# Residual moved into the convolution's PSUM accumulation, with the input transform split into inner and outer parts and the buffers and engine schedules rearranged

A Trainium2 kernel in raw Bass, reviewed for correctness before it was run.

## The reference

~~~python
import numpy as np
import jax
import jax.numpy as jnp
def _softmax(x, axis=-1):
    return jax.nn.softmax(x, axis=axis)
def _gelu(x):
    return jax.nn.gelu(x, approximate=True)
def _silu(x):
    return jax.nn.silu(x)
def _sigmoid(x):
    return jax.nn.sigmoid(x)
def _layernorm(x, axis=-1, eps=1e-05):
    m = jnp.mean(x, axis=axis, keepdims=True)
    v = jnp.var(x, axis=axis, keepdims=True)
    return (x - m) / jnp.sqrt(v + eps)
def _scatter_add(tgt, idx, src, axis=0):
    return tgt.at[idx].add(src)
def _segment_sum(src, seg, n):
    return jax.ops.segment_sum(src, seg, n)
kernel_name = 'mk_conv_seq_d1_conv_nchw256_r4_f70084'
def setup_inputs(seed: int=0):
    np.random.seed(seed)
    _w = jnp.asarray
    def _rec_inputs():
        import jax
        import jax.numpy as jnp
        _gk = jax.random.key(seed)
        x = -0.0002091 + 1 * jax.random.normal(jax.random.fold_in(_gk, 1), (32, 64, 56, 56), jnp.float32)
        return x
    x = _rec_inputs()
    def _L0_conv_setup():
        import jax, jax.numpy as jnp
        import numpy as np
        EPS = 1e-05
        def _conv3x3(x, w, stride=1):
            return jax.lax.conv_general_dilated(x, w, window_strides=(stride, stride), padding=((1, 1), (1, 1)), dimension_numbers=('NCHW', 'OIHW', 'NCHW'))
        def _bn(x, gamma, beta, mean, var):
            inv = gamma * jax.lax.rsqrt(var + EPS)
            return x * inv[None, :, None, None] + (beta - mean * inv)[None, :, None, None]
        key = jax.random.key(seed)
        ks = jax.random.split(key, 11)
        N, C, H, W = (32, 64, 56, 56)
        x = jax.random.normal(ks[0], (N, C, H, W), dtype=jnp.float32)
        fan = C * 9
        w1 = jax.random.normal(ks[1], (C, C, 3, 3), dtype=jnp.float32) / np.sqrt(fan)
        w2 = jax.random.normal(ks[2], (C, C, 3, 3), dtype=jnp.float32) / np.sqrt(fan)
        g1 = jax.random.uniform(ks[3], (C,), dtype=jnp.float32, minval=0.5, maxval=1.5)
        b1 = jax.random.normal(ks[4], (C,), dtype=jnp.float32) * 0.1
        m1 = jax.random.normal(ks[5], (C,), dtype=jnp.float32) * 0.1
        v1 = jax.random.uniform(ks[6], (C,), dtype=jnp.float32, minval=0.5, maxval=1.5)
        g2 = jax.random.uniform(ks[7], (C,), dtype=jnp.float32, minval=0.5, maxval=1.5)
        b2 = jax.random.normal(ks[8], (C,), dtype=jnp.float32) * 0.1
        m2 = jax.random.normal(ks[9], (C,), dtype=jnp.float32) * 0.1
        v2 = jax.random.uniform(ks[10], (C,), dtype=jnp.float32, minval=0.5, maxval=1.5)
        return {'x': x, 'w1': w1, 'g1': g1, 'b1': b1, 'm1': m1, 'v1': v1, 'w2': w2, 'g2': g2, 'b2': b2, 'm2': m2, 'v2': v2}
    _L0_conv_all = _L0_conv_setup()
    _L0_conv_in = {k: v for k, v in _L0_conv_all.items() if k in ('w1', 'g1', 'b1', 'm1', 'v1', 'w2', 'g2', 'b2', 'm2', 'v2')}
    del _L0_conv_all
    return {'x': x, 'L0_conv_w1': _L0_conv_in['w1'], 'L0_conv_g1': _L0_conv_in['g1'], 'L0_conv_b1': _L0_conv_in['b1'], 'L0_conv_m1': _L0_conv_in['m1'], 'L0_conv_v1': _L0_conv_in['v1'], 'L0_conv_w2': _L0_conv_in['w2'], 'L0_conv_g2': _L0_conv_in['g2'], 'L0_conv_b2': _L0_conv_in['b2'], 'L0_conv_m2': _L0_conv_in['m2'], 'L0_conv_v2': _L0_conv_in['v2']}
def reference(x, L0_conv_w1, L0_conv_g1, L0_conv_b1, L0_conv_m1, L0_conv_v1, L0_conv_w2, L0_conv_g2, L0_conv_b2, L0_conv_m2, L0_conv_v2):
    import jax
    import jax.numpy as jnp
    def _L0_conv_ref(x, w1, g1, b1, m1, v1, w2, g2, b2, m2, v2):
        import jax, jax.numpy as jnp
        import numpy as np
        EPS = 1e-05
        def _conv3x3(x, w, stride=1):
            return jax.lax.conv_general_dilated(x, w, window_strides=(stride, stride), padding=((1, 1), (1, 1)), dimension_numbers=('NCHW', 'OIHW', 'NCHW'))
        def _bn(x, gamma, beta, mean, var):
            inv = gamma * jax.lax.rsqrt(var + EPS)
            return x * inv[None, :, None, None] + (beta - mean * inv)[None, :, None, None]
        identity = x
        out = jax.nn.relu(_bn(_conv3x3(x, w1, stride=1), g1, b1, m1, v1))
        out = _bn(_conv3x3(out, w2, stride=1), g2, b2, m2, v2)
        return jax.nn.relu(out + identity)
    def _gn(v, G=32, eps=1e-05):
        B_, C_, H_, W_ = v.shape
        g = v.reshape(B_, G, C_ // G, H_, W_)
        m = jnp.mean(g, axis=(2, 3, 4), keepdims=True)
        s = jnp.var(g, axis=(2, 3, 4), keepdims=True)
        return ((g - m) / jnp.sqrt(s + eps)).reshape(v.shape)
    def _ln_c(v, eps=1e-06):
        m = jnp.mean(v, axis=1, keepdims=True)
        s = jnp.var(v, axis=1, keepdims=True)
        return (v - m) / jnp.sqrt(s + eps)
    def _ln_t(v, eps=1e-05):
        m = jnp.mean(v, axis=-1, keepdims=True)
        s = jnp.var(v, axis=-1, keepdims=True)
        return (v - m) / jnp.sqrt(s + eps)
    def _to_tokens(v):
        B_, C_, H_, W_ = v.shape
        return v.reshape(B_, C_, H_ * W_).transpose(0, 2, 1)
    def _from_tokens(t, like):
        B_, C_, H_, W_ = like.shape
        return t.transpose(0, 2, 1).reshape(B_, C_, H_, W_)
    x = _L0_conv_ref(x, L0_conv_w1, L0_conv_g1, L0_conv_b1, L0_conv_m1, L0_conv_v1, L0_conv_w2, L0_conv_g2, L0_conv_b2, L0_conv_m2, L0_conv_v2)
    return x
_drawn_inputs = setup_inputs
def setup_inputs(seed=0):
    import zlib
    import numpy as np
    out = dict(_drawn_inputs(seed))
    spreads = {}
    factors = {}
    for name, (base, spread) in spreads.items():
        noise = np.random.default_rng([zlib.crc32(name.encode()), seed]).standard_normal(out[name].shape)
        drawn = base * np.exp(spread * noise) if base else spread * noise
        out[name] = jnp.asarray(drawn.astype(out[name].dtype))
    for name, factor in factors.items():
        out[name] = (out[name] * factor).astype(out[name].dtype)
    return out
~~~

## The kernel before

This version passed the check below.

~~~python
from contextlib import ExitStack
import concourse.bass as bass
from concourse import mybir
F32 = mybir.dt.float32
F32R = mybir.dt.float32r
ALU = mybir.AluOpType
ACT = mybir.ActivationFunctionType
EPS = 1e-5
XBUFS = 4
OUTER = {1: {0: 0, 3: 1}, 2: {3: 0, 0: 1}}
INNER = {1: 0, 2: 1}
EVEN, ODD, SUM_T1, SUM_T2 = range(4)
def residual_block(nc, x, w1, w2, gammas, variances, by_channel, out):
    N, C, H, W = x.shape
    P = 2 * C
    NQ = H // 2
    NP = NQ + 1
    WQ = W // 2
    TAPS = 9
    assert P == 128 and N % 4 == 0
    HALF1 = ((0, (NP + 1) // 2), ((NP + 1) // 2, NP))
    HALF2 = ((0, NQ // 2), (NQ // 2, NQ))
    XPART = ((0, HALF1[0][1]), (HALF1[0][1], NQ))
    MAXN = HALF1[0][1] * WQ
    HPLANE = NP * (WQ + 1) + 1
    with ExitStack() as ctx:
        def sb(name, shape, dt=F32):
            return ctx.enter_context(nc.sbuf_tensor(name, shape, dt))
        def sem(name):
            return ctx.enter_context(nc.semaphore(name))
        x_sb = sb("x_sb", [P, XBUFS, NQ, W + 2])
        t_x = sb("t_x", [P, 4, NQ, WQ])
        x_hi = sb("x_hi", [P, 2, 4, NQ + 2, WQ], F32R)
        x_lo = sb("x_lo", [P, 2, 4, NQ + 2, WQ], F32R)
        hidden = sb("hidden", [P, 2 * (HPLANE + 1)])
        t_inner = sb("t_inner", [P, 2, 2, NP, WQ])
        t_outer = sb("t_outer", [P, 2, NP, WQ])
        h_hi = sb("h_hi", [P, 2, 2, NP, WQ], F32R)
        h_lo = sb("h_lo", [P, 2, 2, NP, WQ], F32R)
        z = sb("z", [P, 2, 2, MAXN])
        out_sb = sb("out_sb", [P, 2, NQ // 2, W])
        w_raw = {1: sb("w1_raw", [P, 3, 3, C]), 2: sb("w2_raw", [P, 3, 3, C])}
        gam = sb("gam", [P, 2 * C + 2])
        var = sb("var", [P, 2 * C + 2])
        inv = sb("inv", [P, 2 * C + 2])
        tmp = sb("tmp", [P, 2 * C + 2])
        bn_cols = sb("bn_cols", [P, 4, 2])
        bias = sb("bias", [P, 2])
        g_t = {1: sb("g1_t", [P, 4, 3, C]), 2: sb("g2_t", [P, 4, 3, C])}
        g_sum = {1: sb("g1_sum", [P, 3, C]), 2: sb("g2_sum", [P, 3, C])}
        wmat = {1: sb("w1_mat", [P, 4, 2, P]), 2: sb("w2_mat", [P, 4, 2, P])}
        w_hi = {1: sb("w1_hi", [P, 4, 2, P], F32R), 2: sb("w2_hi", [P, 4, 2, P], F32R)}
        w_lo = {1: sb("w1_lo", [P, 4, 2, P], F32R), 2: sb("w2_lo", [P, 4, 2, P], F32R)}
        psum = ctx.enter_context(nc.psum_tensor("psum", [P, 2, 4, 512], F32))
        x_in = [sem(f"x_in{i}") for i in range(XBUFS)]
        w_in = {1: sem("w1_in"), 2: sem("w2_in")}
        bn_in = sem("bn_in")
        zeroed = sem("zeroed")
        bits_set = sem("bits_set")
        bn_step = sem("bn_step")
        std_ready = sem("std_ready")
        bn_ready = sem("bn_ready")
        w_ready = {1: sem("w1_ready"), 2: sem("w2_ready")}
        prep = {1: sem("prep1"), 2: sem("prep2")}
        tx_ready = sem("tx_ready")
        xhi_ready = sem("xhi_ready")
        xlo_ready = sem("xlo_ready")
        th_ready = sem("th_ready")
        hhi_ready = sem("hhi_ready")
        hlo_ready = sem("hlo_ready")
        inner = {1: sem("inner1"), 2: sem("inner2")}
        z_ready = {1: sem("z1_ready"), 2: sem("z2_ready")}
        res_ready = sem("res_ready")
        joined = {1: sem("joined1"), 2: sem("joined2")}
        outer = {1: sem("outer1"), 2: sem("outer2")}
        hidden_ready = sem("hidden_ready")
        out_ready = sem("out_ready")
        stored = [sem("stored_a"), sem("stored_b")]
        x_rows = x.rearrange("n c (j p) w -> n p c j w", p=2)
        out_rows = out.rearrange("n c (j p) w -> n p c j w", p=2)
        hid_data = hidden[:, 0:2 * (HPLANE + 1)].rearrange("p (s r) -> p s r", s=2)[:, :, 0:NP * (WQ + 1)] \
            .rearrange("p s (r c) -> p s r c", c=WQ + 1)
        hid_cols = hidden[:, 0:2 * HPLANE].rearrange("p (s r) -> p s r", s=2)[:, :, 0:NP * (WQ + 1)] \
            .rearrange("p s (r c) -> p s r c", c=WQ + 1)
        def wait(eng, semaphore, value):
            if isinstance(value, int) and value <= 0:
                return
            eng.wait_ge(semaphore, value)
        def run(eng, step):
            for s in (-1, 0, 1):
                step(s, s % 4)
            with eng.Fori(0, (N - 4) // 4) as turn:
                for k in range(4):
                    step(turn * 4 + (2 + k), (2 + k) % 4)
            for s in range(N - 2, N + 2):
                step(s, s % 4)
        def there_is(s, image):
            return not isinstance(s, int) or 0 <= image < N
        X_BLOCKS = ((0, 0, 1, 0), (0, 1, 0, 0), (0, 1, 1, 1), (1, 0, 0, 1), (1, 0, 1, 2), (1, 1, 0, 2))
        HID_BLOCKS = ((0, 0, 0, 1), (0, 0, 1, 0), (0, 1, 0, 0), (1, 0, 1, 2), (1, 1, 0, 2), (1, 1, 1, 1))
        def prepare_weights(eng, conv, blocks):
            done = [0]
            def after(ins):
                done[0] += 1
                ins.then_inc(prep[conv], 1)
                eng.wait_ge(prep[conv], done[0])
            w, g, total, mat = w_raw[conv], g_t[conv], g_sum[conv], wmat[conv]
            after(eng.memset(mat[:], 0.0))
            eng.wait_ge(w_in[conv], 32)
            eng.wait_ge(bn_ready, 1)
            c0 = (conv - 1) * C
            scale = inv[:, c0:c0 + C].unsqueeze(1).broadcast_to((P, TAPS, C))
            flat = w[:].rearrange("p a b c -> p (a b) c")
            after(eng.tensor_tensor(flat, flat, scale, ALU.mult))
            after(eng.tensor_tensor(total[:], w[:, :, 0, :], w[:, :, 2, :], ALU.add))
            after(eng.tensor_tensor(g[:, 1], total[:], w[:, :, 1, :], ALU.add))
            after(eng.tensor_tensor(g[:, 2], total[:], w[:, :, 1, :], ALU.subtract))
            after(eng.tensor_scalar(g[:, 1:3], g[:, 1:3], 0.5, None, ALU.mult))
            after(eng.tensor_copy(g[:, 0], w[:, :, 0, :]))
            after(eng.tensor_scalar(g[:, 3], w[:, :, 2, :], -1.0, None, ALU.mult))
            for far, ki, mo, kh in blocks:
                half = slice(ki * C, ki * C + C)
                after(eng.tensor_copy(mat[half, :, far, mo * C:mo * C + C], g[half, :, kh, :]))
            after(eng.tensor_copy(w_hi[conv][:], mat[:]))
            eng.tensor_tensor(w_lo[conv][:], mat[:], w_hi[conv][:].bitcast(F32),
                              ALU.subtract).then_inc(w_ready[conv], 1)
        def before_conv2(n):
            return (2, n - 1) if isinstance(n, int) and n == N - 1 else (1, n + 1)
        def load(eng, n, k):
            wait(eng, res_ready, 2 * (n - XBUFS) + 2)
            for parity in range(2):
                eng.dma_start(x_sb[parity * C:parity * C + C, k, :, 1:W + 1],
                              x_rows[n, parity]).then_inc(x_in[k], 16)
        block = ctx.enter_context(nc.Block())
        @block.sync
        def _(sp):
            def store(n, half):
                j0, j1 = HALF2[half]
                wait(sp, out_ready, 2 * n + half + 1)
                for parity in range(2):
                    sp.dma_start(out_rows[n, parity][:, j0:j1, :],
                                 out_sb[parity * C:parity * C + C, half]).then_inc(stored[half], 16)
            sp.dma_start(gam[:, 0:2 * C], gammas.partition_broadcast(P)).then_inc(bn_in, 16)
            sp.dma_start(var[:, 0:2 * C], variances.partition_broadcast(P)).then_inc(bn_in, 16)
            for parity in range(2):
                half = slice(parity * C, parity * C + C)
                sp.dma_start(bn_cols[half], by_channel).then_inc(bn_in, 16)
                sp.dma_start(w_raw[1][half], w1).then_inc(w_in[1], 16)
            for parity in range(2):
                sp.dma_start(w_raw[2][parity * C:parity * C + C], w2).then_inc(w_in[2], 16)
            def step(s, k):
                if not isinstance(s, int) or s + 2 < N:
                    load(sp, s + 2, (k + 2) % XBUFS)
                if there_is(s, s - 2):
                    store(s - 2, 0)
                    store(s - 2, 1)
            run(sp, step)
            for half in range(2):
                sp.wait_ge(stored[half], 32 * N)
        @block.gpsimd
        def _(pool):
            for t in (x_hi, x_lo):
                for b in range(2):
                    for row in (0, NQ + 1):
                        nc.gpsimd.memset(t[:, b, :, row, :].bitcast(F32), 0.0).then_inc(zeroed, 1)
            prepare_weights(pool, 2, HID_BLOCKS)
            def residual(n, k, half):
                j0, j1 = HALF2[half]
                pool.wait_ge(z_ready[2], 2 * n + half + 1)
                both = z[:, half, :, 0:(j1 - j0) * WQ].rearrange("p s (j q) -> p s j q", q=WQ)
                nc.gpsimd.tensor_tensor(both, both,
                                        x_sb[:, k, j0:j1, 1:W + 1].rearrange("p j (q s) -> p s j q", s=2),
                                        ALU.add).then_inc(res_ready, 1)
            def step(s, k):
                if there_is(s, s - 1):
                    residual(s - 1, (k + 3) % XBUFS, 0)
                    residual(s - 1, (k + 3) % XBUFS, 1)
            run(pool, step)
        @block.vector
        def _(dve):
            nc.vector.memset(x_sb[:, :, :, 0:1], 0.0)
            nc.vector.memset(x_sb[:, :, :, W + 1:W + 2], 0.0)
            nc.vector.memset(hidden[:], 0.0).then_inc(zeroed, 1)
            done = [0]
            def after(ins):
                done[0] += 1
                ins.then_inc(bn_step, 1)
                dve.wait_ge(bn_step, done[0])
            dve.wait_ge(bn_in, 16 * 4)
            nc.vector.tensor_copy(gam[:, 2 * C:], bn_cols[:, 0, :])
            after(nc.vector.tensor_copy(var[:, 2 * C:], bn_cols[:, 1, :]))
            after(nc.vector.tensor_scalar(var[:], var[:], EPS, None, ALU.add))
            dve.wait_ge(std_ready, 1)
            after(nc.vector.reciprocal(inv[:], inv[:]))
            after(nc.vector.tensor_tensor(tmp[:], inv[:], inv[:], ALU.mult))
            after(nc.vector.tensor_tensor(tmp[:], tmp[:], var[:], ALU.mult))
            after(nc.vector.tensor_scalar(tmp[:], tmp[:], -0.5, 1.5, ALU.mult, ALU.add))
            after(nc.vector.tensor_tensor(inv[:], inv[:], tmp[:], ALU.mult))
            after(nc.vector.tensor_tensor(inv[:], inv[:], gam[:], ALU.mult))
            after(nc.vector.tensor_tensor(bias[:], bn_cols[:, 3, :], inv[:, 2 * C:2 * C + 2], ALU.mult))
            nc.vector.tensor_tensor(bias[:], bn_cols[:, 2, :], bias[:], ALU.subtract).then_inc(bn_ready, 1)
            prepare_weights(dve, 1, X_BLOCKS)
            def transform_x(n, k, part):
                j0, j1 = XPART[part]
                rows = x_sb[:, k, j0:j1, :]
                if part == 0:
                    dve.wait_ge(x_in[k], (n - k) * (32 // XBUFS) + 32)
                wait(dve, xlo_ready, 2 * (n - 1) + part + 1)
                nc.vector.tensor_tensor(t_x[:, 0:2, j0:j1, :].rearrange("p s j q -> p j q s"),
                                        rows[:, :, 0:W].rearrange("p j (q s) -> p j q s", s=2),
                                        rows[:, :, 2:W + 2].rearrange("p j (q s) -> p j q s", s=2),
                                        ALU.subtract)
                even = rows[:, :, 1:W + 1].rearrange("p j (q s) -> p j q s", s=2)[:, :, :, 0]
                odd = rows[:, :, 1:W + 1].rearrange("p j (q s) -> p j q s", s=2)[:, :, :, 1]
                nc.vector.tensor_tensor(t_x[:, 2, j0:j1, :], even, odd, ALU.add)
                nc.vector.tensor_tensor(t_x[:, 3, j0:j1, :], odd, even, ALU.subtract).then_inc(tx_ready, 1)
            def split_x(n, b, part):
                j0, j1 = XPART[part]
                dve.wait_ge(xhi_ready, 2 * n + part + 1)
                nc.vector.tensor_tensor(x_lo[:, b, :, j0 + 1:j1 + 1, :].rearrange("p s j q -> p s (j q)"),
                                        t_x[:, :, j0:j1, :].rearrange("p s j q -> p s (j q)"),
                                        x_hi[:, b, :, j0 + 1:j1 + 1, :].rearrange("p s j q -> p s (j q)")
                                        .bitcast(F32), ALU.subtract).then_inc(xlo_ready, 1)
            def join(conv, n, half, before):
                r0, r1 = (HALF1, HALF2)[conv - 1][half]
                width = (r1 - r0) * WQ
                dve.wait_ge(z_ready[1] if conv == 1 else res_ready, 2 * n + half + 1)
                dve.wait_ge(inner[conv], 2 * (2 * n + half) + 2)
                wait(dve, *((hidden_ready if before[0] == 1 else out_ready), 2 * before[1] + half + 1))
                t1 = psum[:, half, SUM_T1, 0:width].unsqueeze(1).broadcast_to((P, 2, width))
                nc.vector.tensor_tensor(psum[:, half, EVEN:ODD + 1, 0:width], t1, z[:, half, :, 0:width],
                                        ALU.add).then_inc(joined[conv], 1)
            def transform_hidden(n, b, half):
                k0, k1 = HALF1[half]
                dve.wait_ge(hidden_ready, 2 * n + half + 1)
                wait(dve, hlo_ready, 2 * (n - 1) + half + 1)
                cols = hid_cols[:, :, k0:k1, :]
                nc.vector.tensor_tensor(t_outer[:, :, k0:k1, :], cols[:, :, :, 0:WQ], cols[:, :, :, 1:WQ + 1],
                                        ALU.subtract)
                even = hid_data[:, 0, k0:k1, 0:WQ]
                odd = hid_data[:, 1, k0:k1, 0:WQ]
                wait(dve, inner[2], 4 * (n - 1))
                nc.vector.tensor_tensor(t_inner[:, b, 0, k0:k1, :], even, odd, ALU.add)
                nc.vector.tensor_tensor(t_inner[:, b, 1, k0:k1, :], odd, even, ALU.subtract) \
                    .then_inc(th_ready, 1)
            def split_hidden(n, b, half):
                k0, k1 = HALF1[half]
                dve.wait_ge(hhi_ready, 2 * n + half + 1)
                nc.vector.tensor_tensor(h_lo[:, b, :, k0:k1, :].rearrange("p s k q -> p s (k q)"),
                                        t_outer[:, :, k0:k1, :].rearrange("p s k q -> p s (k q)"),
                                        h_hi[:, b, :, k0:k1, :].rearrange("p s k q -> p s (k q)")
                                        .bitcast(F32), ALU.subtract).then_inc(hlo_ready, 1)
            def step(s, k):
                ahead, now, last = there_is(s, s + 1), there_is(s, s), there_is(s, s - 1)
                if ahead:
                    transform_x(s + 1, (k + 1) % XBUFS, 0)
                if last:
                    split_hidden(s - 1, (k + 1) % 2, 0)
                if there_is(s, s - 2):
                    join(2, s - 2, 1, before_conv2(s - 2))
                if last:
                    transform_hidden(s - 1, (k + 1) % 2, 1)
                if now:
                    join(1, s, 0, (2, s - 2))
                if last:
                    split_hidden(s - 1, (k + 1) % 2, 1)
                if ahead:
                    transform_x(s + 1, (k + 1) % XBUFS, 1)
                    split_x(s + 1, (k + 1) % 2, 0)
                if now:
                    join(1, s, 1, (2, s - 2))
                if ahead:
                    split_x(s + 1, (k + 1) % 2, 1)
                if last:
                    join(2, s - 1, 0, before_conv2(s - 1))
                if now:
                    transform_hidden(s, k % 2, 0)
            run(dve, step)
        @block.scalar
        def _(act):
            load(act, 0, 0)
            act.wait_ge(bn_step, 2)
            nc.scalar.activation(inv[:], var[:], ACT.Sqrt).then_inc(std_ready, 1)
            def high_x(n, b, part):
                j0, j1 = XPART[part]
                act.wait_ge(tx_ready, 2 * n + part + 1)
                wait(act, outer[1], 2 * (n - 1))
                nc.scalar.activation(x_hi[:, b, :, j0 + 1:j1 + 1, :].rearrange("p s j q -> p s (j q)"),
                                     t_x[:, :, j0:j1, :].rearrange("p s j q -> p s (j q)"),
                                     ACT.Copy).then_inc(xhi_ready, 1)
            def high_hidden(n, b, half):
                k0, k1 = HALF1[half]
                act.wait_ge(th_ready, 2 * n + half + 1)
                wait(act, outer[2], 2 * (n - 1))
                nc.scalar.activation(h_hi[:, b, :, k0:k1, :].rearrange("p s k q -> p s (k q)"),
                                     t_outer[:, :, k0:k1, :].rearrange("p s k q -> p s (k q)"),
                                     ACT.Copy).then_inc(hhi_ready, 1)
            def copy_sum(conv, n, half):
                r0, r1 = (HALF1, HALF2)[conv - 1][half]
                width = (r1 - r0) * WQ
                act.wait_ge(inner[conv], 2 * (2 * n + half) + 1)
                t2 = psum[:, half, SUM_T2, 0:width]
                nc.scalar.activation(z[:, half, 0, 0:width], t2, ACT.Identity, bias=bias[:, conv - 1:conv])
                nc.scalar.activation(z[:, half, 1, 0:width], t2, ACT.Identity, bias=bias[:, conv - 1:conv],
                                     scale=-1.0).then_inc(z_ready[conv], 1)
            def relu_hidden(n, half):
                k0, k1 = HALF1[half]
                act.wait_ge(outer[1], 2 * n + half + 1)
                wait(act, th_ready, 2 * (n - 1) + half + 1)
                src = psum[:, half, EVEN:ODD + 1, 0:(k1 - k0) * WQ].rearrange("p s (r q) -> p s r q", q=WQ)
                if half == 0:
                    nc.scalar.activation(hid_data[0:C, :, 0, 0:WQ], src[0:C, :, 0, :], ACT.Relu)
                    nc.scalar.activation(hid_data[:, :, 1:k1, 0:WQ], src[:, :, 1:, :], ACT.Relu) \
                        .then_inc(hidden_ready, 1)
                else:
                    end = k1 - k0 - 1
                    nc.scalar.activation(hid_data[C:P, :, NP - 1, 0:WQ], src[C:P, :, end, :], ACT.Relu)
                    nc.scalar.activation(hid_data[:, :, k0:NP - 1, 0:WQ], src[:, :, 0:end, :], ACT.Relu) \
                        .then_inc(hidden_ready, 1)
            def relu_out(n, half):
                j0, j1 = HALF2[half]
                act.wait_ge(outer[2], 2 * n + half + 1)
                wait(act, stored[half], 32 * n)
                nc.scalar.activation(
                    out_sb[:, half].rearrange("p j (q s) -> p s j q", s=2),
                    psum[:, half, EVEN:ODD + 1, 0:(j1 - j0) * WQ].rearrange("p s (j q) -> p s j q", q=WQ),
                    ACT.Relu).then_inc(out_ready, 1)
            def step(s, k):
                ahead, now, last = there_is(s, s + 1), there_is(s, s), there_is(s, s - 1)
                if last:
                    relu_hidden(s - 1, 1)
                    high_hidden(s - 1, (k + 1) % 2, 0)
                if ahead:
                    high_x(s + 1, (k + 1) % 2, 0)
                if now:
                    if isinstance(s, int) and s == 0:
                        act.wait_ge(bn_ready, 1)
                        act.wait_ge(zeroed, 9)
                    copy_sum(1, s, 0)
                if there_is(s, s - 2):
                    relu_out(s - 2, 0)
                if last:
                    high_hidden(s - 1, (k + 1) % 2, 1)
                if now:
                    copy_sum(1, s, 1)
                if there_is(s, s - 2):
                    relu_out(s - 2, 1)
                if ahead:
                    high_x(s + 1, (k + 1) % 2, 1)
                if last:
                    copy_sum(2, s - 1, 0)
                if now:
                    relu_hidden(s, 0)
                if last:
                    copy_sum(2, s - 1, 1)
            run(act, step)
        @block.tensor
        def _(pe):
            THREE_PASSES = {1: ((x_hi, w_hi[1]), (x_lo, w_hi[1]), (x_hi, w_lo[1])),
                            2: ((h_hi, w_hi[2]), (h_lo, w_hi[2]), (h_hi, w_lo[2]))}
            def sum_products(conv, b, half, i, place, bank, passes, onto):
                r0, r1 = (HALF1, HALF2)[conv - 1][half]
                width = (r1 - r0) * WQ
                todo = [(far, t, w) for far in range(2) for t, w in passes]
                for at, (far, t, w) in enumerate(todo):
                    moving = t[:, b, place, r0 + far:r1 + far, :].rearrange("p r q -> p (r q)")
                    ins = nc.tensor.matmul(psum[:, half, bank, 0:width], w[:, i, far, :], moving,
                                           start=not onto and at == 0, stop=at == len(todo) - 1,
                                           skip_group_check=onto)
                return ins
            def inner_products(conv, n, b, half, before):
                wait(pe, joined[before[0]], 2 * before[1] + half + 1)
                for i, bank in ((2, SUM_T2), (1, SUM_T1)):
                    if conv == 1:
                        place, passes = 2 + INNER[i], THREE_PASSES[1]
                    else:
                        place, passes = INNER[i], ((t_inner, wmat[2]),)
                    sum_products(conv, b, half, i, place, bank, passes, False).then_inc(inner[conv], 1)
            def outer_products(conv, n, b, half):
                pe.wait_ge(joined[conv], 2 * n + half + 1)
                for i, bank in ((0, EVEN), (3, ODD)):
                    ins = sum_products(conv, b, half, i, OUTER[conv][i], bank, THREE_PASSES[conv], True)
                ins.then_inc(outer[conv], 1)
            pe.wait_ge(zeroed, 9)
            for half in range(2):
                for bank in (EVEN, ODD):
                    nc.tensor.matmul(psum[:, half, bank, 0:MAXN], hidden[:, 0:P], hidden[:, 0:MAXN],
                                     start=True, stop=True).then_inc(bits_set, 1)
            pe.wait_ge(w_ready[1], 1)
            def step(s, k):
                now, last, store = there_is(s, s), there_is(s, s - 1), there_is(s, s - 2)
                for half in range(2):
                    if now:
                        pe.wait_ge(xlo_ready, 2 * s + half + 1)
                        inner_products(1, s, k % 2, half, (2, s - 2))
                    if store:
                        pe.wait_ge(hlo_ready, 2 * (s - 2) + half + 1)
                        outer_products(2, s - 2, k % 2, half)
                if isinstance(s, int) and s == 1:
                    pe.wait_ge(w_ready[2], 1)
                for half in range(2):
                    if last:
                        pe.wait_ge(th_ready, 2 * (s - 1) + half + 1)
                        inner_products(2, s - 1, (k + 1) % 2, half, before_conv2(s - 1))
                    if now:
                        outer_products(1, s, k % 2, half)
            run(pe, step)
def kernel(**inputs):
    import numpy as np
    import concourse.bacc as bacc
    from concourse.bass_utils import run_bass_kernel_spmd
    def both(name):
        return [np.asarray(inputs[f"L0_conv_{name}{layer}"]) for layer in (1, 2)]
    arrays = {"x": np.ascontiguousarray(inputs["x"])}
    for layer in (1, 2):
        arrays[f"w{layer}"] = np.ascontiguousarray(np.transpose(inputs[f"L0_conv_w{layer}"], (1, 2, 3, 0)))
    arrays["gammas"] = np.concatenate(both("g"))
    arrays["variances"] = np.concatenate(both("v"))
    by_channel = np.stack([np.stack(both(name), axis=-1) for name in "gvbm"], axis=1)
    arrays["by_channel"] = np.ascontiguousarray(by_channel)
    nc = bacc.Bacc("TRN2", target_bir_lowering=False, num_devices=1)
    given = {name: nc.dram_tensor(f"{name}_dram", a.shape, mybir.dt.from_np(a.dtype), kind="ExternalInput").ap()
             for name, a in arrays.items()}
    out = nc.dram_tensor("out_dram", arrays["x"].shape, F32, kind="ExternalOutput").ap()
    residual_block(nc, given["x"], given["w1"], given["w2"], given["gammas"], given["variances"],
                   given["by_channel"], out)
    result = run_bass_kernel_spmd(nc, [{f"{name}_dram": a for name, a in arrays.items()}], core_ids=[0])
    return result.results[0]["out_dram"]
~~~

## The change

The residual add leaves GpSimd. ScalarE seeds the two inner-product banks of the second convolution with 0.5·(even+odd) and 0.5·(even−odd) of the input, and the matmuls accumulate onto those seeds, so the existing join restores even and odd columns. The seeds come from the inner transform of x, now kept four images deep in `x_inner`, so `x_sb` needs only two buffers and is freed once both transforms have read it. The x transform is reorganised into whole-image inner and outer parts with their own semaphores. `t_inner` becomes a single buffer, and the VectorE and ScalarE steps are reordered to match.

~~~diff
--- before.py
+++ after.py
@@ -5,9 +5,10 @@
 F32R = mybir.dt.float32r
 ALU = mybir.AluOpType
 ACT = mybir.ActivationFunctionType
 EPS = 1e-5
-XBUFS = 4
+XBUFS = 2
+TBUFS = 4
 OUTER = {1: {0: 0, 3: 1}, 2: {3: 0, 0: 1}}
 INNER = {1: 0, 2: 1}
 EVEN, ODD, SUM_T1, SUM_T2 = range(4)
 def residual_block(nc, x, w1, w2, gammas, variances, by_channel, out):
@@ -19,22 +20,22 @@
     TAPS = 9
     assert P == 128 and N % 4 == 0
     HALF1 = ((0, (NP + 1) // 2), ((NP + 1) // 2, NP))
     HALF2 = ((0, NQ // 2), (NQ // 2, NQ))
-    XPART = ((0, HALF1[0][1]), (HALF1[0][1], NQ))
     MAXN = HALF1[0][1] * WQ
     HPLANE = NP * (WQ + 1) + 1
     with ExitStack() as ctx:
         def sb(name, shape, dt=F32):
             return ctx.enter_context(nc.sbuf_tensor(name, shape, dt))
         def sem(name):
             return ctx.enter_context(nc.semaphore(name))
         x_sb = sb("x_sb", [P, XBUFS, NQ, W + 2])
-        t_x = sb("t_x", [P, 4, NQ, WQ])
+        x_outer = sb("x_outer", [P, 2, NQ, WQ])
+        x_inner = sb("x_inner", [P, TBUFS, 2, NQ, WQ])
         x_hi = sb("x_hi", [P, 2, 4, NQ + 2, WQ], F32R)
         x_lo = sb("x_lo", [P, 2, 4, NQ + 2, WQ], F32R)
         hidden = sb("hidden", [P, 2 * (HPLANE + 1)])
-        t_inner = sb("t_inner", [P, 2, 2, NP, WQ])
+        t_inner = sb("t_inner", [P, 2, NP, WQ])
         t_outer = sb("t_outer", [P, 2, NP, WQ])
         h_hi = sb("h_hi", [P, 2, 2, NP, WQ], F32R)
         h_lo = sb("h_lo", [P, 2, 2, NP, WQ], F32R)
         z = sb("z", [P, 2, 2, MAXN])
@@ -61,11 +62,11 @@
         std_ready = sem("std_ready")
         bn_ready = sem("bn_ready")
         w_ready = {1: sem("w1_ready"), 2: sem("w2_ready")}
         prep = {1: sem("prep1"), 2: sem("prep2")}
-        tx_ready = sem("tx_ready")
-        xhi_ready = sem("xhi_ready")
-        xlo_ready = sem("xlo_ready")
+        tx_ready = {"inner": sem("tx_inner"), "outer": sem("tx_outer")}
+        xhi_ready = {"inner": sem("xhi_inner"), "outer": sem("xhi_outer")}
+        xlo_ready = {"inner": sem("xlo_inner"), "outer": sem("xlo_outer")}
         th_ready = sem("th_ready")
         hhi_ready = sem("hhi_ready")
         hlo_ready = sem("hlo_ready")
         inner = {1: sem("inner1"), 2: sem("inner2")}
@@ -123,15 +124,20 @@
                 after(eng.tensor_copy(mat[half, :, far, mo * C:mo * C + C], g[half, :, kh, :]))
             after(eng.tensor_copy(w_hi[conv][:], mat[:]))
             eng.tensor_tensor(w_lo[conv][:], mat[:], w_hi[conv][:].bitcast(F32),
                               ALU.subtract).then_inc(w_ready[conv], 1)
+        def x_full(which, k):
+            full, places = (x_outer[:], slice(0, 2)) if which == "outer" else (x_inner[:, k], slice(2, 4))
+            return full.rearrange("p s j q -> p s (j q)"), places
+        def x_part(t, k, places):
+            return t[:, k % 2, places, 1:NQ + 1, :].rearrange("p s j q -> p s (j q)")
         def before_conv2(n):
             return (2, n - 1) if isinstance(n, int) and n == N - 1 else (1, n + 1)
         def load(eng, n, k):
-            wait(eng, res_ready, 2 * (n - XBUFS) + 2)
+            wait(eng, tx_ready["outer"], n - XBUFS + 1)
             for parity in range(2):
-                eng.dma_start(x_sb[parity * C:parity * C + C, k, :, 1:W + 1],
-                              x_rows[n, parity]).then_inc(x_in[k], 16)
+                eng.dma_start(x_sb[parity * C:parity * C + C, k % XBUFS, :, 1:W + 1],
+                              x_rows[n, parity]).then_inc(x_in[k % XBUFS], 16)
         block = ctx.enter_context(nc.Block())
         @block.sync
         def _(sp):
             def store(n, half):
@@ -149,9 +155,9 @@
             for parity in range(2):
                 sp.dma_start(w_raw[2][parity * C:parity * C + C], w2).then_inc(w_in[2], 16)
             def step(s, k):
                 if not isinstance(s, int) or s + 2 < N:
-                    load(sp, s + 2, (k + 2) % XBUFS)
+                    load(sp, s + 2, k + 2)
                 if there_is(s, s - 2):
                     store(s - 2, 0)
                     store(s - 2, 1)
             run(sp, step)
@@ -163,20 +169,8 @@
                 for b in range(2):
                     for row in (0, NQ + 1):
                         nc.gpsimd.memset(t[:, b, :, row, :].bitcast(F32), 0.0).then_inc(zeroed, 1)
             prepare_weights(pool, 2, HID_BLOCKS)
-            def residual(n, k, half):
-                j0, j1 = HALF2[half]
-                pool.wait_ge(z_ready[2], 2 * n + half + 1)
-                both = z[:, half, :, 0:(j1 - j0) * WQ].rearrange("p s (j q) -> p s j q", q=WQ)
-                nc.gpsimd.tensor_tensor(both, both,
-                                        x_sb[:, k, j0:j1, 1:W + 1].rearrange("p j (q s) -> p s j q", s=2),
-                                        ALU.add).then_inc(res_ready, 1)
-            def step(s, k):
-                if there_is(s, s - 1):
-                    residual(s - 1, (k + 3) % XBUFS, 0)
-                    residual(s - 1, (k + 3) % XBUFS, 1)
-            run(pool, step)
         @block.vector
         def _(dve):
             nc.vector.memset(x_sb[:, :, :, 0:1], 0.0)
             nc.vector.memset(x_sb[:, :, :, W + 1:W + 2], 0.0)
@@ -199,50 +193,49 @@
             after(nc.vector.tensor_tensor(inv[:], inv[:], gam[:], ALU.mult))
             after(nc.vector.tensor_tensor(bias[:], bn_cols[:, 3, :], inv[:, 2 * C:2 * C + 2], ALU.mult))
             nc.vector.tensor_tensor(bias[:], bn_cols[:, 2, :], bias[:], ALU.subtract).then_inc(bn_ready, 1)
             prepare_weights(dve, 1, X_BLOCKS)
-            def transform_x(n, k, part):
-                j0, j1 = XPART[part]
-                rows = x_sb[:, k, j0:j1, :]
-                if part == 0:
-                    dve.wait_ge(x_in[k], (n - k) * (32 // XBUFS) + 32)
-                wait(dve, xlo_ready, 2 * (n - 1) + part + 1)
-                nc.vector.tensor_tensor(t_x[:, 0:2, j0:j1, :].rearrange("p s j q -> p j q s"),
+            def inner_x(n, k):
+                dve.wait_ge(x_in[k % XBUFS], (n - k % XBUFS) * (32 // XBUFS) + 32)
+                wait(dve, res_ready, 2 * (n - TBUFS) + 2)
+                cols = x_sb[:, k % XBUFS, :, 1:W + 1].rearrange("p j (q s) -> p j q s", s=2)
+                even, odd = cols[:, :, :, 0], cols[:, :, :, 1]
+                nc.vector.tensor_tensor(x_inner[:, k, 0], even, odd, ALU.add)
+                nc.vector.tensor_tensor(x_inner[:, k, 1], odd, even, ALU.subtract).then_inc(tx_ready["inner"], 1)
+            def outer_x(n, k):
+                wait(dve, xlo_ready["outer"], n)
+                rows = x_sb[:, k % XBUFS]
+                nc.vector.tensor_tensor(x_outer[:].rearrange("p s j q -> p j q s"),
                                         rows[:, :, 0:W].rearrange("p j (q s) -> p j q s", s=2),
                                         rows[:, :, 2:W + 2].rearrange("p j (q s) -> p j q s", s=2),
-                                        ALU.subtract)
-                even = rows[:, :, 1:W + 1].rearrange("p j (q s) -> p j q s", s=2)[:, :, :, 0]
-                odd = rows[:, :, 1:W + 1].rearrange("p j (q s) -> p j q s", s=2)[:, :, :, 1]
-                nc.vector.tensor_tensor(t_x[:, 2, j0:j1, :], even, odd, ALU.add)
-                nc.vector.tensor_tensor(t_x[:, 3, j0:j1, :], odd, even, ALU.subtract).then_inc(tx_ready, 1)
-            def split_x(n, b, part):
-                j0, j1 = XPART[part]
-                dve.wait_ge(xhi_ready, 2 * n + part + 1)
-                nc.vector.tensor_tensor(x_lo[:, b, :, j0 + 1:j1 + 1, :].rearrange("p s j q -> p s (j q)"),
-                                        t_x[:, :, j0:j1, :].rearrange("p s j q -> p s (j q)"),
-                                        x_hi[:, b, :, j0 + 1:j1 + 1, :].rearrange("p s j q -> p s (j q)")
-                                        .bitcast(F32), ALU.subtract).then_inc(xlo_ready, 1)
+                                        ALU.subtract).then_inc(tx_ready["outer"], 1)
+            def split_x(which, n, k):
+                full, places = x_full(which, k)
+                dve.wait_ge(xhi_ready[which], n + 1)
+                nc.vector.tensor_tensor(x_part(x_lo, k, places), full,
+                                        x_part(x_hi, k, places).bitcast(F32),
+                                        ALU.subtract).then_inc(xlo_ready[which], 1)
             def join(conv, n, half, before):
                 r0, r1 = (HALF1, HALF2)[conv - 1][half]
                 width = (r1 - r0) * WQ
-                dve.wait_ge(z_ready[1] if conv == 1 else res_ready, 2 * n + half + 1)
+                dve.wait_ge(z_ready[conv], 2 * n + half + 1)
                 dve.wait_ge(inner[conv], 2 * (2 * n + half) + 2)
                 wait(dve, *((hidden_ready if before[0] == 1 else out_ready), 2 * before[1] + half + 1))
                 t1 = psum[:, half, SUM_T1, 0:width].unsqueeze(1).broadcast_to((P, 2, width))
                 nc.vector.tensor_tensor(psum[:, half, EVEN:ODD + 1, 0:width], t1, z[:, half, :, 0:width],
                                         ALU.add).then_inc(joined[conv], 1)
-            def transform_hidden(n, b, half):
+            def transform_hidden(n, half):
                 k0, k1 = HALF1[half]
                 dve.wait_ge(hidden_ready, 2 * n + half + 1)
                 wait(dve, hlo_ready, 2 * (n - 1) + half + 1)
                 cols = hid_cols[:, :, k0:k1, :]
                 nc.vector.tensor_tensor(t_outer[:, :, k0:k1, :], cols[:, :, :, 0:WQ], cols[:, :, :, 1:WQ + 1],
                                         ALU.subtract)
                 even = hid_data[:, 0, k0:k1, 0:WQ]
                 odd = hid_data[:, 1, k0:k1, 0:WQ]
-                wait(dve, inner[2], 4 * (n - 1))
-                nc.vector.tensor_tensor(t_inner[:, b, 0, k0:k1, :], even, odd, ALU.add)
-                nc.vector.tensor_tensor(t_inner[:, b, 1, k0:k1, :], odd, even, ALU.subtract) \
+                wait(dve, inner[2], 4 * n)
+                nc.vector.tensor_tensor(t_inner[:, 0, k0:k1, :], even, odd, ALU.add)
+                nc.vector.tensor_tensor(t_inner[:, 1, k0:k1, :], odd, even, ALU.subtract) \
                     .then_inc(th_ready, 1)
             def split_hidden(n, b, half):
                 k0, k1 = HALF1[half]
                 dve.wait_ge(hhi_ready, 2 * n + half + 1)
@@ -251,44 +244,53 @@
                                         h_hi[:, b, :, k0:k1, :].rearrange("p s k q -> p s (k q)")
                                         .bitcast(F32), ALU.subtract).then_inc(hlo_ready, 1)
             def step(s, k):
                 ahead, now, last = there_is(s, s + 1), there_is(s, s), there_is(s, s - 1)
-                if ahead:
-                    transform_x(s + 1, (k + 1) % XBUFS, 0)
-                if last:
-                    split_hidden(s - 1, (k + 1) % 2, 0)
+                ka, kl = (k + 1) % 4, (k + 3) % 4
+                if ahead:
+                    inner_x(s + 1, ka)
                 if there_is(s, s - 2):
                     join(2, s - 2, 1, before_conv2(s - 2))
                 if last:
-                    transform_hidden(s - 1, (k + 1) % 2, 1)
+                    transform_hidden(s - 1, 0)
+                    transform_hidden(s - 1, 1)
                 if now:
                     join(1, s, 0, (2, s - 2))
                 if last:
-                    split_hidden(s - 1, (k + 1) % 2, 1)
-                if ahead:
-                    transform_x(s + 1, (k + 1) % XBUFS, 1)
-                    split_x(s + 1, (k + 1) % 2, 0)
+                    split_hidden(s - 1, kl % 2, 0)
+                if ahead:
+                    outer_x(s + 1, ka)
                 if now:
                     join(1, s, 1, (2, s - 2))
-                if ahead:
-                    split_x(s + 1, (k + 1) % 2, 1)
+                if last:
+                    split_hidden(s - 1, kl % 2, 1)
+                if ahead:
+                    split_x("inner", s + 1, ka)
                 if last:
                     join(2, s - 1, 0, before_conv2(s - 1))
-                if now:
-                    transform_hidden(s, k % 2, 0)
+                if ahead:
+                    split_x("outer", s + 1, ka)
             run(dve, step)
         @block.scalar
         def _(act):
             load(act, 0, 0)
             act.wait_ge(bn_step, 2)
             nc.scalar.activation(inv[:], var[:], ACT.Sqrt).then_inc(std_ready, 1)
-            def high_x(n, b, part):
-                j0, j1 = XPART[part]
-                act.wait_ge(tx_ready, 2 * n + part + 1)
+            def high_x(which, n, k):
+                full, places = x_full(which, k)
+                act.wait_ge(tx_ready[which], n + 1)
                 wait(act, outer[1], 2 * (n - 1))
-                nc.scalar.activation(x_hi[:, b, :, j0 + 1:j1 + 1, :].rearrange("p s j q -> p s (j q)"),
-                                     t_x[:, :, j0:j1, :].rearrange("p s j q -> p s (j q)"),
-                                     ACT.Copy).then_inc(xhi_ready, 1)
+                nc.scalar.activation(x_part(x_hi, k, places), full, ACT.Copy).then_inc(xhi_ready[which], 1)
+            def residual(n, k, half):
+                j0, j1 = HALF2[half]
+                width = (j1 - j0) * WQ
+                before = before_conv2(n)
+                act.wait_ge(joined[before[0]], 2 * before[1] + half + 1)
+                for i, bank, share in ((0, SUM_T1, 0.5), (1, SUM_T2, -0.5)):
+                    ins = nc.scalar.activation(psum[:, half, bank, 0:width],
+                                               x_inner[:, k, i, j0:j1, :].rearrange("p j q -> p (j q)"),
+                                               ACT.Copy, scale=share)
+                ins.then_inc(res_ready, 1)
             def high_hidden(n, b, half):
                 k0, k1 = HALF1[half]
                 act.wait_ge(th_ready, 2 * n + half + 1)
                 wait(act, outer[2], 2 * (n - 1))
@@ -326,32 +328,35 @@
                     psum[:, half, EVEN:ODD + 1, 0:(j1 - j0) * WQ].rearrange("p s (j q) -> p s j q", q=WQ),
                     ACT.Relu).then_inc(out_ready, 1)
             def step(s, k):
                 ahead, now, last = there_is(s, s + 1), there_is(s, s), there_is(s, s - 1)
+                ka, kl = (k + 1) % 4, (k + 3) % 4
                 if last:
                     relu_hidden(s - 1, 1)
-                    high_hidden(s - 1, (k + 1) % 2, 0)
-                if ahead:
-                    high_x(s + 1, (k + 1) % 2, 0)
                 if now:
                     if isinstance(s, int) and s == 0:
                         act.wait_ge(bn_ready, 1)
                         act.wait_ge(zeroed, 9)
                     copy_sum(1, s, 0)
                 if there_is(s, s - 2):
                     relu_out(s - 2, 0)
-                if last:
-                    high_hidden(s - 1, (k + 1) % 2, 1)
+                if ahead:
+                    high_x("inner", s + 1, ka)
                 if now:
                     copy_sum(1, s, 1)
+                if last:
+                    high_hidden(s - 1, kl % 2, 0)
+                    residual(s - 1, kl, 0)
                 if there_is(s, s - 2):
                     relu_out(s - 2, 1)
-                if ahead:
-                    high_x(s + 1, (k + 1) % 2, 1)
-                if last:
+                if last:
+                    high_hidden(s - 1, kl % 2, 1)
                     copy_sum(2, s - 1, 0)
+                    residual(s - 1, kl, 1)
                 if now:
                     relu_hidden(s, 0)
+                if ahead:
+                    high_x("outer", s + 1, ka)
                 if last:
                     copy_sum(2, s - 1, 1)
             run(act, step)
         @block.tensor
@@ -362,21 +367,21 @@
                 r0, r1 = (HALF1, HALF2)[conv - 1][half]
                 width = (r1 - r0) * WQ
                 todo = [(far, t, w) for far in range(2) for t, w in passes]
                 for at, (far, t, w) in enumerate(todo):
-                    moving = t[:, b, place, r0 + far:r1 + far, :].rearrange("p r q -> p (r q)")
+                    planes = t if t is t_inner else t[:, b]
+                    moving = planes[:, place, r0 + far:r1 + far, :].rearrange("p r q -> p (r q)")
                     ins = nc.tensor.matmul(psum[:, half, bank, 0:width], w[:, i, far, :], moving,
                                            start=not onto and at == 0, stop=at == len(todo) - 1,
                                            skip_group_check=onto)
                 return ins
-            def inner_products(conv, n, b, half, before):
-                wait(pe, joined[before[0]], 2 * before[1] + half + 1)
+            def inner_products(conv, b, half):
                 for i, bank in ((2, SUM_T2), (1, SUM_T1)):
                     if conv == 1:
                         place, passes = 2 + INNER[i], THREE_PASSES[1]
                     else:
                         place, passes = INNER[i], ((t_inner, wmat[2]),)
-                    sum_products(conv, b, half, i, place, bank, passes, False).then_inc(inner[conv], 1)
+                    sum_products(conv, b, half, i, place, bank, passes, conv == 2).then_inc(inner[conv], 1)
             def outer_products(conv, n, b, half):
                 pe.wait_ge(joined[conv], 2 * n + half + 1)
                 for i, bank in ((0, EVEN), (3, ODD)):
                     ins = sum_products(conv, b, half, i, OUTER[conv][i], bank, THREE_PASSES[conv], True)
@@ -390,20 +395,23 @@
             def step(s, k):
                 now, last, store = there_is(s, s), there_is(s, s - 1), there_is(s, s - 2)
                 for half in range(2):
                     if now:
-                        pe.wait_ge(xlo_ready, 2 * s + half + 1)
-                        inner_products(1, s, k % 2, half, (2, s - 2))
+                        pe.wait_ge(xlo_ready["inner"], s + 1)
+                        wait(pe, joined[2], 2 * (s - 2) + half + 1)
+                        inner_products(1, k % 2, half)
                     if store:
                         pe.wait_ge(hlo_ready, 2 * (s - 2) + half + 1)
                         outer_products(2, s - 2, k % 2, half)
                 if isinstance(s, int) and s == 1:
                     pe.wait_ge(w_ready[2], 1)
                 for half in range(2):
                     if last:
                         pe.wait_ge(th_ready, 2 * (s - 1) + half + 1)
-                        inner_products(2, s - 1, (k + 1) % 2, half, before_conv2(s - 1))
+                        pe.wait_ge(res_ready, 2 * (s - 1) + half + 1)
+                        inner_products(2, (k + 1) % 2, half)
                     if now:
+                        pe.wait_ge(xlo_ready["outer"], s + 1)
                         outer_products(1, s, k % 2, half)
             run(pe, step)
 def kernel(**inputs):
     import numpy as np
~~~

## The check

The check is the build for the chip, then a run in the instruction-level simulator with its race detector on. The run must end, and the outputs must be finite and agree with the reference within bounds. The ways it can end:

A. it passes
B. a data race: two accesses to the same memory (SBUF, PSUM or DRAM) that nothing orders, a PSUM bank conflict among them
C. a semaphore race: a wait that different increments can meet, or an increment or clear that is not ordered with a wait and can change what the wait sees
D. deadlock or hang: instructions wait on each other for ever, whether the build finds the cycle, the simulator stops, or the run times out
E. NaN or inf turns up in an output or on the way
F. wrong values: finite, but they differ from the reference by more than the check allows
G. a read of memory that was never written or still holds another tile's data, or an access out of bounds
H. the build refuses the kernel: no space, an operand or instruction that the hardware rules do not allow, or a check of the builder such as low-precision accumulation
I. the chip stops the program with an error

## The review, before the run

**Accumulating onto the seed (least trusted).** Conv 2 inner products now run with `start=False`, onto data that ScalarE wrote. The Trainium skill's PSUM page says engine writes leave the written-bits alone, and that a matmul without the first flag adds only where the bit is set.
- The only clears in SUM_T1/SUM_T2 come from conv 1, with `start=True`. Its matmuls then set 420 columns in half 0 and 392 in half 1 on all 128 partitions.
- Conv 2 uses 392 columns in either half, so every bit it needs is set. Conv 1 of images 0 and 1 precedes conv 2 of image 0. Images 30 and 31 run back to back with no clear between them.

**Algebra.** T1 gains 0.5(e+o). T2 gains −0.5(o−e). `join` forms T1+T2 and T1−T2, which add e and o. Rows `j0:j1` and partitions match the old GpSimd add. fp32 rounding is negligible.

**Order on the SUM banks.**
- `residual(n)` waits `joined[1] >= 2(n+1)+half+1`, so copy_sum and join of conv 1 image n+1 have finished reading.
- For n=31 it waits `joined[2] >= 61+half`, which is image 30.
- PE waits `res_ready >= 2(s-1)+half+1` before accumulating. The next conv 1 waits `joined[2]`.
- At s=1 that wait is skipped. PE has already passed `joined[1]` 1 and 2 in step 0.
- `z` reuse is ordered through the same chain. No two engines meet in one bank.

**x_sb, two deep.** `load(n)` waits `tx_ready["outer"] >= n-1`, so `outer_x(n-2)` is done, and `inner_x(n-2)` precedes it on VectorE. The `x_in` threshold `(n - k % 2)*16 + 32` gives 32, 64, … per buffer. The previous pair of DMAs has been consumed before the next pair starts.

**x_inner, four deep.** The wait `res_ready >= 2(n-4)+2` covers the last reader, `residual(n-4)`. In the loop the first value is 2·(3−4)+2 = 0, which is harmless.

**x_outer, x_hi, x_lo.**
- `outer_x(n)` waits `xlo_ready["outer"] >= n`.
- `high_x` waits `outer[1] >= 2(n-1)`, so PE has finished image n−2 in that buffer. `split_x` inherits this through `xhi_ready`.
- PE may read planes 2:4 while planes 0:2 are being written; the bytes are disjoint.
- `outer_products(1)` now has its own `xlo_ready["outer"]` wait.

**t_inner, single.** `inner[2]` rises by 4 per image, and the wait is `4*n`. PE half 0 reads rows 0–14 while half 1 writes rows 15–28. `t_outer` and `hidden` are disjoint by row in the same way. The old prologue already had such unordered disjoint accesses.

**Deadlock, step s.**
- ScalarE's `relu_hidden(s-1,1)` needs only PE's previous step. It frees `join(2,s-2,1)`, which frees PE's second half.
- `join(1,s,0)` needs `copy_sum(1,s,0)` and `relu_out(s-2,0)`, both early on ScalarE.
- `residual(s-1,0)` needs that join. PE's `inner(2,s-1,0)` needs the residual, and `copy_sum(2,s-1,0)` follows.
- `join(1,s,1)` needs `copy_sum(1,s,1)` and `relu_out(s-2,1)`, both ahead of `residual(s-1,1)`.
- `high_x("outer")` follows `outer_x`; the final `split_x` closes the step.
- Steps −1, 0, 1 and 30–33 also resolve. At s=32, `residual(31,1)` waits `joined[2] >= 62`, met by `join(2,30,1)` at the head of that VectorE step.
- SP's load in step s needs `outer_x(s)` from step s−1.

**Safe.**
- SBUF use of the changed buffers falls from 51,520 to 50,848 bytes per partition.
- PSUM is unchanged at 8 banks, and the one semaphore more is harmless.
- GpSimd now only zeroes pads and prepares weights. `zeroed` still reaches 9.
- No use of `XPART` or `t_x` remains. The `t is t_inner` branch gives the right rank.
- `ACT.Copy` with `scale=share` writes fp32 to PSUM. That the builder takes a scale on Copy is a call form the old code did not show.

Chances: A 0.87, B 0.04, C 0.01, D 0.02, E 0.005, F 0.03, G 0.005, H 0.02, I 0.00.

Forecast: A.

## The result

The version passed the check.

## Why

The result is consistent with the ordering and the counts in the code. One run of this version is known, plus the pass of the version before; no run with a part left out is shown. Every slip below is therefore reasoned from the code and not run.

**The seed in the SUM banks.** Conv 2 passes `conv == 2` as `onto`, so `start=not onto and at == 0` is false for all its inner matmuls. By the Trainium skill's PSUM page, they add only where the written-bit is set.
- Conv 1 inner products are the only ones that clear these banks, and they set bits on 420 columns in half 0 and 392 in half 1.
- Conv 2 needs 392 in each half, so half 1 fits with nothing to spare.
- Image 31 has no conv 1 ahead of it in step 32, but image 30's conv 2 clears nothing, so the bits stay set.
- Had conv 2 kept `False` there, the first matmul would have overwritten the seed. The residual would be gone, and the values finite and wrong.

**Signs.** The shares 0.5 and -0.5 act on even+odd and odd−even. `join` forms T1+T2 and T1−T2, which add even and odd. With +0.5 on both, the residual's two columns would be swapped.

**Who may write the banks.** `act.wait_ge(joined[before[0]], 2 * before[1] + half + 1)` holds the seed until the bank's previous user has been joined. `pe.wait_ge(res_ready, 2 * (s - 1) + half + 1)` then holds the matmuls until the seed is there.
- PE no longer waits on that join before conv 2's inner products, and inherits it through `res_ready`.
- For image 31 the wait is on `joined[2]`, at 61 and 62. If `before_conv2` returned conv 1 of image 32, the wait would be 65 on a count that ends at 64, and ScalarE would hang.

**`x_sb`, two deep.** `wait(eng, tx_ready["outer"], n - XBUFS + 1)` lets image n load after `outer_x(n-2)`. That is VectorE's last read of the buffer, since `inner_x(n-2)` comes earlier on the same engine, and the residual now reads `x_inner`. Waiting on the inner count would have let the DMA overwrite columns that `outer_x` had yet to read.

**`x_inner`, four deep.** In VectorE's step s, `inner_x(s+1)` stands first and `join(1, s, 1, ...)` later. `residual(s-1, kl, 1)` on ScalarE waits for that join.
- The wait `2 * (n - TBUFS) + 2` needs only `residual(s-3, ·, 1)`, from an earlier step.
- A wait two images back would need `residual(s-1, ·, 1)`. The head of the step would wait for something behind it on the same engine, which is a deadlock.

**`t_inner`, single.** `wait(dve, inner[2], 4 * n)` asks for all four increments of every earlier image. The old `4 * (n - 1)` would be too little on its own. In this step order, though, `join(2, s - 2, 1, ...)` stands ahead of `transform_hidden(s - 1, 0)` on VectorE and has already waited for `inner[2]` to reach the same count, so the order does not rest on this wait alone.

**The split x transform.** Conv 1's inner products wait on `xlo_ready["inner"]` and its outer products on `xlo_ready["outer"]`. The planes 0:2 and 2:4 do not overlap, so PE may read one pair while the other is written.

Not settled: how close any value came to the bounds, whether the schedule gains time, and which of these orders the race detector relied on.

## On a chip

A simulator pass leaves open real timing and the exact float32r rounding behind the hi/lo split, about which nothing is shown. The new step itself, adding onto ScalarE-written PSUM where the bit is set, matches behaviour that the Trainium skill's PSUM page describes for trn2, though that page's summary rule asks for a seed of 0, which is safe whatever the bits are; by the code each SUM bank gets its bits from conv 1 first; no chip run of this kernel is shown.

## The review in hindsight

The review forecast A, and the check passed. Two steps decided it. One compared the columns whose bits conv 1 sets (420 and 392) with the 392 that conv 2 needs, and carried that through images 30 and 31. The other walked one step across ScalarE, VectorE and PE in code order to rule out a cycle.

Its open doubt, `ACT.Copy` with `scale=share` into PSUM, is closed by the pass: the build took it.

Two details are loose.
- "`relu_hidden(s-1,1)` needs only PE's previous step" leaves out its wait on `th_ready`. That wait is met by VectorE's previous step, so the conclusion stands.
- It says the old "prologue" had unordered disjoint accesses. That holds for `hidden`, where nothing orders `relu_hidden(0, 1)` against the `transform_hidden` of image 0, half 0, but not for `t_inner`. In the old code, VectorE ran `transform_hidden(s-1, ·, 1)` before `join(1, s, 0, ...)`, and PE waited on that join before conv 2's half 0, so the two were ordered. Only the last image, in the epilogue, waited on an earlier conv 2 join instead. The new code has the same shape through `res_ready`: the overlap described can arise only for image 31. The disjoint rows make it safe either way.

## What to carry to other kernels

When a matmul group is changed to accumulate onto data that another engine wrote, count which columns and partitions have their written-bits set, by which earlier matmul, and check the last trips where that matmul no longer runs; ScalarE and VectorE writes neither set nor clear the bits. When a wait moves from one engine to another, follow the chain to see that the old waiter still inherits it. When a buffer's depth changes, find its last reader and place it in code order against the new wait: a wait that reaches too few images back can depend on work behind it on the same engine.
